# A change to a kernel

A Trainium2 kernel in raw Bass. Each change is traced through the code before it is run; then its result is given, and at the end why.

## The inputs

From the reference program:

~~~python
kernel_name = 'mk_xattn_ffn_d2_seqx_r8_3e7f0e'
~~~

The reference program's inputs, by name, type and shape:

~~~text
x: float32 [16, 128, 256]
ctx_2048: float32 [16, 128, 256]
L0_xattn_ssm_kernel: float32 [16, 256]
L0_xattn_D: float32 [16]
L0_ffn_gate_weight: float32 [16, 256]
L0_ffn_e_score_correction_bias: float32 [16]
L0_ffn_gate_w: float32 [16, 128, 256]
L0_ffn_up_w: float32 [16, 128, 256]
L0_ffn_down_w: float32 [16, 256, 128]
L0_ffn_sh_gate_w: float32 [256, 256]
L0_ffn_sh_up_w: float32 [256, 256]
L0_ffn_sh_down_w: float32 [256, 256]
L1_ffn_Wg: float32 [8, 256]
L1_ffn_W1: float32 [896, 256]
L1_ffn_W2: float32 [256, 896]
L1_ffn_W3: float32 [896, 256]
L1_ffn_A1: float32 [8, 32, 256]
L1_ffn_B1: float32 [8, 896, 32]
L1_ffn_A2: float32 [8, 32, 896]
L1_ffn_B2: float32 [8, 256, 32]
L1_ffn_A3: float32 [8, 32, 256]
L1_ffn_B3: float32 [8, 896, 32]
~~~

## The kernel

This version passes the check below. Parts that the changes do not touch are left out, as marked.

~~~python
import concourse.bass as bass
from concourse import mybir
from contextlib import ExitStack
UPTO = 4
FP32 = mybir.dt.float32
F32R = mybir.dt.float32r
BF16 = mybir.dt.bfloat16
ALU = mybir.AluOpType
ACT = mybir.ActivationFunctionType
AX = mybir.AxisListType
P = 128
BATCH = 16
SEQ = 128
DIM = 256
TOKENS = BATCH * SEQ
TILES = TOKENS // P
HALVES = DIM // P
EPS = 1e-5
HEADS = 16
HEAD_DIM = 8
CHUNK_B = 8
CHUNKS = BATCH // CHUNK_B
PAIRS = CHUNK_B * HEAD_DIM * HEAD_DIM
KPAD = 3 * P
# ... lines 25 to 29 left out
SHARED_BLOCKS = 2
FBLOCKS = EXPERTS + SHARED_BLOCKS
MOE_COLS = 3 * DIM
# ... lines 33 to 38 stand in the diff
SPLIT_EARLY = HEADS // 2
STAGES, LATE_STAGES = 4, 2
SHARED_STEPS = TOKEN_GROUPS * SHARED_BLOCKS
SENTINELS = 8 - TOP_EXPERTS
SOFTMAX_SCALE = DIM ** -0.5
# ... lines 44 to 52 left out
def build(nc, a, out):
    x_rows = a["x"].rearrange("(t p) d -> p t d", p=P)
    out_rows = out.rearrange("(t p) d -> p t d", p=P)
    kpad_dram = nc.dram_tensor("kpad_scratch", [HEADS, KPAD], FP32).ap()
# ... lines 57 to 60 left out
    with ExitStack() as whole:
        def keep(name, shape, dt=FP32):
            return whole.enter_context(nc.sbuf_tensor(name, shape, dt))
        ident = keep("ident", [P, P])
        norm = (keep("stats", [P, TILES, 6]), keep("meanvar", [P, TILES, 2]), keep("rstd", [P, TILES]),
                keep("minus_half", [P, TILES]))
        banks = [whole.enter_context(nc.psum_tensor(f"bank{i}", [P, 512], FP32)) for i in range(8)]
        def split_weights(stack, name, shape):
            return (stack.enter_context(nc.sbuf_tensor(name + "_hi", shape, F32R)),
                    stack.enter_context(nc.sbuf_tensor(name + "_lo", shape, F32R)))
        def far(name, shape, dt=F32R):
            return whole.enter_context(nc.sbuf_tensor(name, shape, dt, side="right"))
        with ExitStack() as residual:
            x_sb = residual.enter_context(nc.sbuf_tensor("x_sb", [P, TILES, DIM], FP32))
            with ExitStack() as weights:
                w = split_weights(weights, "moe_w", [P, FBLOCKS, MOE_COLS])
                with ExitStack() as queries:
                    q_t = queries.enter_context(nc.sbuf_tensor("q_t", [P, HALVES, TOKENS], FP32, side="right"))
# ... lines 79 to 94 left out
            if UPTO < 4:
                with ExitStack() as s:
                    stored = s.enter_context(nc.semaphore("stored"))
                    block = s.enter_context(nc.Block())
                    @block.sync
                    def _(sp):
                        sp.dma_start(out_rows, x_sb[:, :, :]).then_inc(stored, 16)
                        sp.wait_ge(stored, 16)
        if UPTO > 3:
            with ExitStack() as memory:
                lora_experts(nc, memory, out_rows, mask_dram, rw_dram, x_dram_rows, *x_parts, *w, masks, ctx_ring,
                             banks)
def conv_phase(nc, memory, a, x_rows, kpad_dram, ident, x_sb, norm, q_t, w_hi, w_lo, banks):
    stats, meanvar, rstd, minus_half = norm
    def sb(name, shape, dt=FP32):
        return memory.enter_context(nc.sbuf_tensor(name, shape, dt))
    ctx_t = sb("ctx_t", [P, HALVES, TOKENS])
    toeplitz = sb("toeplitz", [P, HEADS, 2 * P])
    y = sb("y", [P, 4, DIM])
    kv = sb("kv", [P, 2, HALVES, PAIRS])
    prod = sb("prod", [P, 2, PAIRS])
# ... lines 116 to 138 stand in the diff
            nc.gpsimd.memset(ident[:, :], 0.0).then_inc(ident_zero, 1)
            nc.gpsimd.memset(minus_half[:, :], -0.5)
# ... lines 141 to 219 stand in the diff
                    pool.wait_ge(hi_split, k + 1)
                    nc.gpsimd.tensor_tensor(w_lo[:, n, :], stage[:, k % STAGES, :], w_hi[:, n, :].bitcast(FP32),
                                            ALU.subtract).then_inc(lo_split, 1)
                for c in range(CHUNKS):
                    pool.wait_ge(conv_done, CHUNKS * h + c + 1)
                    for m in range(HALVES):
                        feat = ctx_t[:, m, :].rearrange("p (b t) -> p b t", t=SEQ)[
                            :, c * CHUNK_B:(c + 1) * CHUNK_B, bass.ds(h * HEAD_DIM, HEAD_DIM)]
                        last = nc.gpsimd.tensor_tensor(
# ... lines 229 to 249 stand in the diff
                query = [q_t[:, m, :].rearrange("p (b t) -> p b t", t=SEQ)[
                    :, c * CHUNK_B:(c + 1) * CHUNK_B, h * HEAD_DIM:(h + 1) * HEAD_DIM] for m in range(HALVES)]
                for m in range(HALVES):
                    if n >= 1:
# ... lines 254 to 260 stand in the diff
                    nc.vector.reduce_sum(query[m], prod[:, m, :].rearrange(
                        "p (b j i) -> p b j i", j=HEAD_DIM, i=HEAD_DIM), axis=AX.X).then_inc(reduced, 1)
def split_products(hi_lo_a, hi_lo_b):
    (a_hi, a_lo), (b_hi, b_lo) = hi_lo_a, hi_lo_b
    return ((a_hi, b_hi), (a_hi, b_lo), (a_lo, b_hi))
def conv_end_phase(nc, memory, a, ident, x_sb, norm, q_t, x_hi, x_lo, banks):
    stats, meanvar, rstd, minus_half = norm
    def sb(name, shape, dt=FP32):
        return memory.enter_context(nc.sbuf_tensor(name, shape, dt))
    gate_sb = sb("moe_gate", [P, HALVES, EXPERTS])
    y, x_t = sb("moe_y", [P, 4, DIM]), sb("moe_x_t", [P, 2, HALVES, 2 * P])
    back_banks, turn_banks, logit_bank = banks[0:4], banks[4:6], banks[7]
    PAIRS_T = TILES // 2
    with ExitStack() as s:
        def sem(name):
            return s.enter_context(nc.semaphore(name))
        att_turned, x_added, stats_done, mv_done, rstd_half, rstd_done, gate_loaded = map(sem, (
            "att_turned", "x_added", "stats_done", "mv_done", "rstd_half", "rstd_done", "gate_loaded"))
        y_ready, turned, xt_copied, hi_done, lo_done, logits_done = map(
            sem, ("y_ready", "turned", "xt_copied", "hi_done", "lo_done", "logits_done"))
        block = s.enter_context(nc.Block())
        @block.sync
        def _(sp):
            sp.dma_start(gate_sb[:, :, :], a["moe_gate"]).then_inc(gate_loaded, 16)
        @block.vector
        def _(dve):
            for i in range(PAIRS_T + 1):
                if i < PAIRS_T:
                    tiles = slice(2 * i, 2 * i + 2)
                    dve.wait_ge(att_turned, i + 1)
                    nc.vector.tensor_tensor(x_sb[:, tiles, :], x_sb[:, tiles, :],
                                            back_banks[i % 4][:, :].rearrange("p (t d) -> p t d", t=2),
                                            ALU.add).then_inc(x_added, 1)
# ... lines 294 to 312 left out
        def _(pool):
            for i in range(PAIRS_T + 2):
                if i < PAIRS_T:
                    tiles = slice(2 * i, 2 * i + 2)
                    pool.wait_ge(mv_done, i + 1)
                    nc.gpsimd.tensor_scalar_add(rstd[:, tiles], meanvar[:, tiles, 1], EPS).then_inc(rstd_half, 1)
                    pool.wait_ge(rstd_half, i + 1)
                    nc.gpsimd.tensor_tensor(rstd[:, tiles], rstd[:, tiles], minus_half[:, tiles],
                                            ALU.pow).then_inc(rstd_done, 1)
                if i >= 2:
                    n = i - 2
                    pool.wait_ge(hi_done, n + 1)
                    cols = slice(2 * P * n, 2 * P * (n + 1))
                    nc.gpsimd.tensor_tensor(x_lo[:, :, cols], x_t[:, n % 2, :, :], x_hi[:, :, cols].bitcast(FP32),
                                            ALU.subtract).then_inc(lo_done, 1)
        @block.scalar
        def _(act):
            for n in range(PAIRS_T):
                act.wait_ge(turned, n + 1)
                if n >= 2:
                    act.wait_ge(lo_done, n - 1)
                    act.wait_ge(logits_done, n - 1)
                nc.scalar.copy(x_t[:, n % 2, :, :], turn_banks[n % 2][:, :].rearrange(
                    "p (c t) -> p c t", c=HALVES)).then_inc(xt_copied, 1)
                act.wait_ge(xt_copied, n + 1)
                nc.scalar.copy(x_hi[:, :, 2 * P * n:2 * P * (n + 1)], x_t[:, n % 2, :, :]).then_inc(hi_done, 1)
        @block.tensor
        def _(pe):
# ... lines 341 to 350 left out
            for i in range(PAIRS_T + 2):
                if i + 2 < PAIRS_T:
                    attention_back(i + 2)
                if 1 <= i <= PAIRS_T:
                    n = i - 1
                    pe.wait_ge(y_ready, n + 1)
                    if n >= 2:
                        pe.wait_ge(xt_copied, n - 1)
                    for c in range(HALVES):
                        for k in range(2):
                            last = nc.tensor.transpose(turn_banks[n % 2][:, (2 * c + k) * P:(2 * c + k + 1) * P],
                                                       y[:, (2 * n + k) % 4, c * P:(c + 1) * P], ident[:, :])
# ... lines 363 to 375 left out
def pick_first_max(dve_step, nc, values, shape, order, scratch):
# ... lines 377 to 379 left out
    dve_step(nc.vector.tensor_tensor(hit, values, top_wide, ALU.is_equal))
    dve_step(nc.vector.tensor_tensor(hit, hit, order, ALU.mult))
    dve_step(nc.vector.reduce_max(top_hit, hit, axis=AX.X))
# ... lines 383 to 388 stand in the diff
        return memory.enter_context(nc.sbuf_tensor(name, shape, dt))
    T, E, G, PER = TILES, EXPERTS, GROUPS, EXPERTS // GROUPS
    scores, weights = sb("scores", [P, T, E]), sb("router_weights", [P, T, E])
# ... lines 392 to 398 left out
    stage = sb("late_stage", [P, LATE_STAGES, MOE_COLS])
    late = W_ORDER[SPLIT_EARLY:]
# ... lines 401 to 403 left out
    gate_banks, up_banks, out_banks, shared_banks = banks[0:2], banks[2:4], banks[4:6], (banks[4:6], banks[6:8])
    router_bank = banks[6]
    with ExitStack() as s:
        def sem(name):
            return s.enter_context(nc.semaphore(name))
        bias_loaded, order_done, sigmoid_done, step, w_transposed, w_copied, w_stored = map(sem, (
            "bias_loaded", "order_done", "sigmoid_done", "step", "w_transposed", "w_copied", "w_stored"))
        w_loaded = [sem(f"w_loaded{i}") for i in range(W_SLOTS)]
        gu_done, silu_done, prod_done, act_ready, hi_done, lo_done, down_done, x_added = map(sem, (
            "gu_done", "silu_done", "prod_done", "act_ready", "hi_done", "lo_done", "down_done", "x_added"))
        shared_lo, hi_split, lo_split = map(sem, ("shared_lo_done", "hi_split", "lo_split"))
        staged = [sem(f"staged{i}") for i in range(LATE_STAGES)]
        stats_done, mv_done, rstd_step, ctx_loaded = map(sem, ("stats_done", "mv_done", "rstd_step", "ctx_loaded"))
        block = s.enter_context(nc.Block())
# ... lines 418 to 422 left out
        def _(sp):
            sp.sem_inc(act_ready, W_SLOTS)
            sp.dma_start(bias_sb[:, :], a["moe_bias"].partition_broadcast(P)).then_inc(bias_loaded, 16)
            for k, n in enumerate(late):
                if k >= LATE_STAGES:
                    sp.wait_ge(lo_split, k - LATE_STAGES + 1)
                sp.dma_start(stage[:, k % LATE_STAGES, :], a["moe_weights"][n]).then_inc(staged[k % LATE_STAGES], 16)
            for half in range(2):
                sp.wait_ge(w_copied, half + 1)
                sp.dma_start(w_dram.rearrange("e (t k) -> t e k", k=P)[half * 8:half * 8 + 8], w_t[:, half, :])\
                  .then_inc(w_stored, 16)
            sp.wait_ge(w_stored, 32)
            with sp.Fori(0, TOKEN_GROUPS) as g:
                for e in range(EXPERTS):
                    sp.wait_ge(act_ready, g * EXPERTS + e + 1)
                    sp.dma_start(w_ring[:, e % W_SLOTS, :],
                                 w_dram[e, bass.ds(g * GROUP_T, GROUP_T)].partition_broadcast(P))\
                      .then_inc(w_loaded[e % W_SLOTS], 16)
            for b in range(CTX_SLOTS):
                load_ctx(sp, a, ctx_ring, b, ctx_loaded)
            sp.wait_ge(ctx_loaded, 32 * CTX_SLOTS)
        @block.tensor
        def _(pe):
            def gate_up(F, n, token):
                for bank, off in ((gate_banks[n % 2], 0), (up_banks[n % 2], HALVES * P)):
                    last = None
                    for c in range(HALVES):
                        cols = slice(off + c * P, off + (c + 1) * P)
# ... lines 451 to 513 left out
        def _(act_eng):
# ... lines 515 to 541 left out
            for m in range(SHARED_STEPS):
                silu_of(m + 1, m + 1)
                shared_high_part(m)
                for k in late_splits(m):
                    act_eng.wait_ge(staged[k % LATE_STAGES], 16 * (k // LATE_STAGES + 1))
                    nc.scalar.copy(w_hi[:, late[k], :], stage[:, k % LATE_STAGES, :]).then_inc(hi_split, 1)
                if m == SHARED_STEPS - SHARED_BLOCKS:
                    act_eng.wait_ge(w_transposed, 1)
                    for half in range(2):
                        nc.scalar.copy(w_t[:, half, :], router_bank[:, half * P:(half + 1) * P]).then_inc(w_copied, 1)
# ... lines 552 to 557 left out
        def _(pool):
# ... lines 559 to 561 left out
            for m in range(SHARED_STEPS):
# ... lines 563 to 565 left out
                nc.gpsimd.tensor_tensor(act_lo[:, m % 2, :], act[:, m % 2, :], act_hi[:, m % 2, :].bitcast(FP32),
                                        ALU.subtract).then_inc(shared_lo, 1)
                for k in late_splits(m):
                    pool.wait_ge(hi_split, k + 1)
                    n = late[k]
                    nc.gpsimd.tensor_tensor(w_lo[:, n, :], stage[:, k % LATE_STAGES, :], w_hi[:, n, :].bitcast(FP32),
                                            ALU.subtract).then_inc(lo_split, 1)
            pool.wait_ge(shared_lo, SHARED_STEPS)
            pool.sem_inc(lo_done, 2)
            with pool.Fori(0, TOKEN_GROUPS) as g:
                for e in range(EXPERTS):
                    pool.wait_ge(w_loaded[e % W_SLOTS], 16 * (g * (EXPERTS // W_SLOTS) + e // W_SLOTS + 1))
                    pool.wait_ge(prod_done, step_of(g, e) + 1)
# ... lines 579 to 590 stand in the diff
            def dve_step(ins):
                steps[0] += 1
                ins.then_inc(step, 1)
                dve.wait_ge(step, steps[0])
# ... lines 595 to 597 left out
            def group_scores():
# ... lines 599 to 601 left out
                dve_step(nc.vector.tensor_tensor(choice[:, :, 0:E], scores[:, :, :],
                                                 bias_sb[:, :].unsqueeze(1).broadcast_to([P, T, E]), ALU.add))
# ... lines 604 to 648 left out
            def product(F, n, into):
                dve.wait_ge(silu_done, F + 1)
                nc.vector.tensor_tensor(into[:, n % 2, :], silu[:, n % 2, :], up_banks[n % 2][:, :],
                                        ALU.mult).then_inc(prod_done, 1)
# ... lines 653 to 659 left out
            def low_part(g, n):
                dve.wait_ge(hi_done, step_of(g, n) + 1)
                nc.vector.tensor_tensor(act_lo[:, n % 2, :], act[:, n % 2, :], act_hi[:, n % 2, :].bitcast(FP32),
                                        ALU.subtract).then_inc(lo_done, 1)
            def add_to_x(g, from_banks, down_steps):
                dve.wait_ge(down_done, down_steps)
                for o in range(2):
                    rows = x_sb[:, bass.ds(g * 4 + 2 * o, 2), :]
                    nc.vector.tensor_tensor(rows, rows, from_banks[o][:, :].rearrange("p (t d) -> p t d", t=2),
                                            ALU.add).then_inc(x_added, 1)
            def add_experts_to_x(g):
                add_to_x(g, out_banks, step_of(g, EXPERTS))
                for k in range(4):
                    if k % 2 == 0:
                        dve.wait_ge(x_added, 2 * TOKEN_GROUPS + 2 * g + 1 + k // 2)
# ... lines 675 to 684 stand in the diff
                    low_part(g, n - 1)
                if not last_group:
                    expert_product(g + 1, 0)
                low_part(g, EXPERTS - 1)
                if not last_group:
# ... lines 690 to 696 stand in the diff
            pick_group(0)
            shared_product(1)
# ... lines 699 to 716 left out
            add_to_x(TOKEN_GROUPS - 1, shared_banks[1], SHARED_STEPS)
            low_part(0, 0)
# ... lines 719 to 732 stand in the diff
    LAST = BATCH + 7
    T, E, HT = TILES, LORA_EXPERTS, TILES // 2
    stage = sb("lora_stage", [P, W_SLOTS_L, W_COLS])
    y, weights, scaled = sb("att_y", [P, 2, DIM]), sb("att_weights", [P, 3, HALVES, DIM]), sb("att_scaled", [P, 2, DIM])
# ... lines 737 to 743 stand in the diff
    top, top_hit, prob_sum = sb("picked_top", [P, PICKS, HT]), sb("lora_top_hit", [P, HT]), sb("lora_total", [P, HT])
    masks_t, rw_t = sb("masks_t", [P, P], BF16), sb("rw_t", [HT * PICKS, P])
    score_banks, out_banks, turn_banks, logit_banks = banks[0:2], banks[2:4], banks[4:6], banks[6:8]
    router_bank = logit_banks[0]
    with ExitStack() as s:
        def sem(name):
# ... lines 750 to 756 stand in the diff
            sem, ("stats_done", "mv_done", "eps_added", "rstd_done", "z_ready", "turned", "xt_copied", "x_hi_done",
                  "x_lo_done", "logits_done"))
# ... lines 759 to 766 stand in the diff
                sp.wait_ge(picks_copied, 2 * half + 1)
                sp.dma_start(mask_dram.rearrange("e (t k) -> t e k", k=P)[half * HT:(half + 1) * HT], masks_t[:, :])\
                  .then_inc(picks_stored, 16)
                sp.wait_ge(picks_copied, 2 * half + 2)
                sp.dma_start(rw_dram.rearrange("e (t k) -> t e k", k=P)[half * HT:(half + 1) * HT], rw_t[:, :])\
                  .then_inc(picks_stored, 16)
                sp.wait_ge(picks_stored, 32 * (half + 1))
            def store_x(n):
                tiles = slice(4 * n, 4 * n + 4)
                sp.wait_ge(x_added, 4 * n + 4)
                sp.dma_start(x_dram[:, tiles, :], x_sb[:, tiles, :]).then_inc(x_stored, 16)
            sp.dma_start(gate_sb[:, :, :], a["lora_gate"]).then_inc(gate_loaded, 16)
            for b in range(BATCH):
                if b >= CTX_SLOTS:
# ... lines 781 to 800 stand in the diff
        @block.gpsimd
# ... lines 802 to 814 stand in the diff
                    cols = slice(P * t, P * (t + 1))
                    nc.gpsimd.tensor_tensor(x_lo[:, :, cols], x_t[:, t % 2, :, :], x_hi[:, :, cols].bitcast(FP32),
                                            ALU.subtract).then_inc(x_lo_done, 1)
                if 3 <= i < BATCH + 3:
                    b = i - 3
                    pool.wait_ge(mv_done, b + 1)
                    nc.gpsimd.tensor_scalar_add(rstd2[:, b:b + 1], meanvar2[:, b, 1:2], EPS).then_inc(eps_added, 1)
                    pool.wait_ge(eps_added, b + 1)
                    nc.gpsimd.tensor_tensor(rstd2[:, b:b + 1], rstd2[:, b:b + 1], minus_half[:, 0:1],
                                            ALU.pow).then_inc(rstd_done, 1)
        @block.scalar
        def _(act):
# ... lines 827 to 829 left out
            def copy_picks(half):
# ... lines 831 to 833 left out
                nc.scalar.copy(masks_t[:, :], router_bank[:, 0:P]).then_inc(picks_copied, 1)
                nc.scalar.copy(rw_t[:, :], router_bank[0:HT * PICKS, P:2 * P]).then_inc(picks_copied, 1)
# ... lines 836 to 868 left out
        def _(pe):
# ... lines 870 to 922 left out
        def _(dve):
            steps = [0]
            def dve_step(ins):
                steps[0] += 1
                ins.then_inc(step, 1)
                dve.wait_ge(step, steps[0])
            wide = [P, HT, E]
            def router_shift(half):
# ... lines 931 to 933 left out
                nc.vector.tensor_tensor(probs[:, :, :], logits, prob_sum[:, :].unsqueeze(2).broadcast_to(wide),
                                        ALU.subtract).then_inc(exp_ready, 1)
            def router_probs(half):
# ... lines 937 to 939 left out
                dve_step(nc.vector.tensor_tensor(probs[:, :, :], probs[:, :, :],
                                                 prob_sum[:, :].unsqueeze(2).broadcast_to(wide), ALU.mult))
            def router_pick(half, k):
# ... lines 943 to 946 left out
                pick_first_max(dve_step, nc, probs[:, :, :], wide, order[:, :].unsqueeze(1).broadcast_to(wide),
# ... lines 948 to 950 left out
                else:
                    dve_step(nc.vector.tensor_tensor(masks[:, :, 1, :], hit[:, :, :], masks[:, :, 0, :],
                                                     ALU.subtract))
            def router_weights(half):
                dve_step(nc.vector.tensor_tensor(prob_sum[:, :], top[:, 0, :], top[:, 1, :], ALU.add))
                dve_step(nc.vector.reciprocal(prob_sum[:, :], prob_sum[:, :]))
# ... lines 957 to 967 stand in the diff
                    nc.vector.tensor_reduce(minus_top[:, i, :], score_banks[i % 2][:, :].rearrange(
                        "p (m d) -> p m d", m=HALVES), AX.X, ALU.max, negate=True).then_inc(top_done, 1)
                if 1 <= i <= BATCH:
                    dve.wait_ge(exp_done, HALVES * i)
                    nc.vector.reciprocal(inverse[:, i - 1, :], total[:, i - 1, :]).then_inc(inverse_done, 1)
                if i + 1 < BATCH:
                    normalize(i + 1)
                if 1 <= i <= BATCH:
# ... lines 976 to 983 left out
                if 3 <= i < BATCH + 3:
                    b = i - 3
                    dve.wait_ge(out_done, b + 1)
                    nc.vector.tensor_tensor(x_sb[:, b, :], x_sb[:, b, :], out_banks[b % 2][:, 0:DIM],
                                            ALU.add).then_inc(x_added, 1)
                if 4 <= i < BATCH + 4:
                    t = i - 4
                    dve.wait_ge(rstd_done, t + 1)
                    if t >= 2:
                        dve.wait_ge(turned, t - 1)
                    nc.vector.tensor_scalar(z[:, t % 2, :], x_sb[:, t, :], meanvar2[:, t, 0:1], rstd2[:, t:t + 1],
                                            ALU.subtract, ALU.mult).then_inc(z_ready, 1)
                if 3 <= i < BATCH + 3:
                    b = i - 3
                    dve.wait_ge(x_added, b + 1)
# ... lines 999 to 1004 stand in the diff
                    router_probs(0)
                if i == HT + 9:
# ... lines 1007 to 1016 left out
def lora_experts(nc, memory, out_rows, mask_dram, rw_dram, x_rows, x_hi, x_lo, w_hi, w_lo, masks, scratch, banks):
    def sb(name, shape, dt=FP32):
        return memory.enter_context(nc.sbuf_tensor(name, shape, dt))
# ... lines 1020 to 1032 left out
    with ExitStack() as s:
        def sem(name):
            return s.enter_context(nc.semaphore(name))
        masks_loaded, rw_loaded, x_loaded, stored = map(sem, ("masks_loaded", "rw_loaded", "x_loaded", "stored"))
        a_done, am_mul, am_hi_done, am_lo_dve, am_lo_pool = map(sem, (
# ... lines 1038 to 1043 left out
        block = s.enter_context(nc.Block())
# ... lines 1045 to 1052 left out
        def _(sp):
            def load_rw(g):
                for k in range(PICKS):
                    sp.dma_start(rw[:, k, :], rw_dram[k, bass.ds(g * GROUP_T, GROUP_T)].partition_broadcast(P))\
                      .then_inc(rw_loaded, 16)
            def load_x(g):
                sp.dma_start(x_g[:, :, :], x_rows[:, bass.ds(g * TG, TG), :]).then_inc(x_loaded, 16)
            def store(g):
                sp.wait_ge(x_added, 2 * g + 4)
                sp.dma_start(out_rows[:, bass.ds(g * TG, TG), :], x_g[:, :, :]).then_inc(stored, 16)
            load_rw(0)
            load_x(0)
            for kind in range(2):
                for half in range(HALVES):
                    source = bass.AP(mask_dram.tensor, (kind * LORA_EXPERTS + half * 4) * TOKENS + TOKENS // 2,
                                     [[TOKENS, 4], [0, RANK], [1, TOKENS // 2]])
                    sp.dma_start(masks[:, kind, half, TOKENS // 2:], source).then_inc(masks_loaded, 16)
            with sp.Fori(0, TOKEN_GROUPS - 1) as g:
                sp.wait_ge(weighted, 2 * FB * (g + 1))
                load_rw(g + 1)
                store(g)
                sp.wait_ge(stored, 16 * (g + 1))
                load_x(g + 1)
            store(TOKEN_GROUPS - 1)
            sp.wait_ge(stored, 16 * TOKEN_GROUPS)
        def weight_cols(chunk, which, c):
            cols = slice(which * DIM + c * P, which * DIM + (c + 1) * P)
            return w_hi[:, chunk, cols], w_lo[:, chunk, cols]
        @block.tensor
        def _(pe):
# ... lines 1083 to 1234 left out
        def _(pool):
            def group(g, last_group):
                for n in range(FB):
                    F = FB * g + n
                    if n == 0:
                        pool.wait_ge(rw_loaded, 16 * PICKS * (g + 1))
                    for k in range(PICKS):
                        pool.wait_ge(prod_done, 2 * F + k + 1)
                        nc.gpsimd.tensor_tensor(f[:, k, :], f[:, k, :], rw[:, k, :], ALU.mult).then_inc(weighted, 1)
                    pool.wait_ge(weighted, 2 * F + 2)
                    nc.gpsimd.tensor_tensor(f[:, 0, :], f[:, 0, :], f[:, 1, :], ALU.add).then_inc(both_done, 1)
                for half in range(HALVES):
                    pool.wait_ge(t_mul, 4 * g + 2 + half + 1)
                    nc.gpsimd.tensor_tensor(f[:, 2 + half, :], f[:, 2 + half, :], f[:, half, :],
                                            ALU.add).then_inc(t_sum, 1)
                if not last_group:
                    for u in POOL_UNITS:
                        low_input_low(pool, nc.gpsimd, g + 1, u)
            for u in POOL_UNITS:
                low_input_low(pool, nc.gpsimd, 0, u)
            with pool.Fori(0, TOKEN_GROUPS - 1) as g:
                group(g, False)
            group(TOKEN_GROUPS - 1, True)
# ... lines 1258 to 1389 left out
~~~

## The check

Each version is built for the chip and then run in the instruction-level simulator with its race detector on. The run must end, and the outputs must be finite and agree with the reference within bounds. A version can fail by a data race, a semaphore race, a deadlock, NaN or inf, wrong values, a read of memory that it has not written, or a refusal by the build. The simulator fills memory that was never written with NaN and refuses most reads of bytes that still belong to an earlier tile. The race detector takes semaphore waits and drains, with what follows from them, as order. Queue order serves between TensorE's matmuls and transposes, except in the row-tile case below; on another engine it does not order a compute instruction's write after an earlier compute instruction's read, whatever the distance. It also counts as data races, when nothing orders them, two engines on one PSUM bank and 32-partition quadrant, reads included; two matmuls from different row tiles of one tiling mode into one bank and quadrant; and two Pool instructions in which different Q7 cores both read or both write the same 16 partitions, the cores being counted from each operand's start partition. A wait on an engine's compute instruction covers its earlier compute instructions. Most reads of SBUF or PSUM bytes last written under another tensor's name are refused, padding included.

## Change 1, to the kernel above

~~~diff
--- before.py
+++ after.py
@@ -33,6 +33,7 @@
 GROUP_T = 512
 TOKEN_GROUPS = TOKENS // GROUP_T
 W_SLOTS = 4
+EARLY_NORM = TILES - TILES // TOKEN_GROUPS
 LAG = 2
 BIG = 1e30
 W_ORDER = [EXPERTS + n for n in range(SHARED_BLOCKS)] + list(range(EXPERTS))
@@ -116,23 +117,37 @@
     kpad = sb("kpad", [HEADS, KPAD])
     d_col = sb("d_col", [HEADS, 1])
     stage = sb("stage", [P, STAGES, MOE_COLS])
+    QUARTERS = 4
     with ExitStack() as s:
         def sem(name):
             return s.enter_context(nc.semaphore(name))
         kpad_zero, k_loaded, d_added, kpad_stored, toeplitz_loaded = map(
             sem, ("kpad_zero", "k_loaded", "d_added", "kpad_stored", "toeplitz_loaded"))
-        x_loaded = [sem(f"x_loaded{i}") for i in range(4)]
+        x_loaded = [sem(f"x_loaded{i}") for i in range(QUARTERS)]
         ctx_loaded, consts, ident_zero = map(sem, ("ctx_loaded", "consts", "ident_zero"))
         stats_done, mv_done, rstd_half, rstd_done = map(sem, ("stats_done", "mv_done", "rstd_half", "rstd_done"))
         y_ready, q_transposed, q_copied = map(sem, ("y_ready", "q_transposed", "q_copied"))
+        kv_ready, conv_done, prod_ready, reduced = map(sem, ("kv_ready", "conv_done", "prod_ready", "reduced"))
+        hi_split, lo_split = sem("hi_split"), sem("lo_split")
+        staged = [sem(f"staged{i}") for i in range(STAGES)]
+        q_banks, conv_banks = banks[4:8], banks[0:4]
+        wide = [P, CHUNK_B, HEAD_DIM, HEAD_DIM]
         block = s.enter_context(nc.Block())
         @block.sync
         def _(sp):
-            for i in range(4):
+            for i in range(QUARTERS):
                 sp.dma_start(x_sb[:, 4 * i:4 * i + 4, :], x_rows[:, 4 * i:4 * i + 4, :]).then_inc(x_loaded[i], 16)
             for h in range(HALVES):
                 sp.dma_start(ctx_t[:, h, :], a["ctx_t"][h]).then_inc(ctx_loaded, 16)
-            sp.wait_ge(ctx_loaded, 32)
+            sp.wait_ge(kpad_stored, 16)
+            for part in range(2):
+                heads = slice(part * HEADS // 2, (part + 1) * HEADS // 2)
+                sp.dma_start(toeplitz[:, heads, :], bass.AP(kpad_dram.tensor, part * HEADS // 2 * KPAD, [
+                    [1, P], [KPAD, HEADS // 2], [1, 2 * P]])).then_inc(toeplitz_loaded, 16)
+            for k, n in enumerate(W_ORDER[:SPLIT_EARLY]):
+                if k >= STAGES:
+                    sp.wait_ge(lo_split, k - STAGES + 1)
+                sp.dma_start(stage[:, k % STAGES, :], a["moe_weights"][n]).then_inc(staged[k % STAGES], 16)
         @block.gpsimd
         def _(pool):
             nc.gpsimd.memset(kpad[:, :], 0.0).then_inc(kpad_zero, 1)
@@ -141,79 +156,15 @@
             pool.wait_ge(ident_zero, 1)
             nc.gpsimd.affine_select(out=ident[:, :], in_=ident[:, :], compare_op=ALU.not_equal, fill=1.0,
                                     base=0, pattern=[[-1, P]], channel_multiplier=1).then_inc(consts, 1)
-            pool.wait_ge(mv_done, 1)
-            nc.gpsimd.tensor_scalar_add(rstd[:, :], meanvar[:, :, 1], EPS).then_inc(rstd_half, 1)
-            pool.wait_ge(rstd_half, 1)
-            nc.gpsimd.tensor_tensor(rstd[:, :], rstd[:, :], minus_half[:, :], ALU.pow).then_inc(rstd_done, 1)
-        @block.scalar
-        def _(act):
-            act.wait_ge(kpad_zero, 1)
-            act.dma_start(kpad[:, P - 1:P - 1 + DIM], a["ssm_kernel"]).then_inc(k_loaded, 16)
-            act.dma_start(d_col[:, :], a["D"]).then_inc(k_loaded, 16)
-            act.wait_ge(d_added, 1)
-            act.dma_start(kpad_dram, kpad[:, :]).then_inc(kpad_stored, 16)
-            act.wait_ge(kpad_stored, 16)
-            act.dma_start(toeplitz[:, :, :],
-                          bass.AP(kpad_dram.tensor, 0, [[1, P], [KPAD, HEADS], [1, 2 * P]])).then_inc(toeplitz_loaded, 16)
-            for n in range(TILES // 2):
-                act.wait_ge(q_transposed, n + 1)
-                nc.scalar.copy(q_t[:, :, n * 2 * P:(n + 1) * 2 * P],
-                               banks[n % 4][:, :].rearrange("p (c t) -> p c t", c=HALVES)).then_inc(q_copied, 1)
-            act.wait_ge(toeplitz_loaded, 16)
-        @block.vector
-        def _(dve):
-            dve.wait_ge(k_loaded, 32)
-            nc.vector.tensor_tensor(kpad[:, P - 1:P], kpad[:, P - 1:P], d_col[:, :], ALU.add).then_inc(d_added, 1)
-            for t in range(TILES):
-                if t % 4 == 0:
-                    dve.wait_ge(x_loaded[t // 4], 16)
-                nc.vector.bn_stats(stats[:, t, :], x_sb[:, t, :]).then_inc(stats_done, 1)
-            for t in range(TILES):
-                dve.wait_ge(stats_done, t + 1)
-                last = nc.vector.bn_aggr(meanvar[:, t, :], stats[:, t, :])
-            last.then_inc(mv_done, 1)
-            dve.wait_ge(rstd_done, 1)
-            for t in range(TILES):
-                if t >= 4 and t % 2 == 0:
-                    dve.wait_ge(q_transposed, t // 2 - 1)
-                last = nc.vector.tensor_scalar(y[:, t % 4, :], x_sb[:, t, :], meanvar[:, t, 0:1], rstd[:, t:t + 1],
-                                               ALU.subtract, ALU.mult)
-                if t % 2:
-                    last.then_inc(y_ready, 1)
-        @block.tensor
-        def _(pe):
-            pe.wait_ge(consts, 1)
-            for n in range(TILES // 2):
-                pe.wait_ge(y_ready, n + 1)
-                if n >= 4:
-                    pe.wait_ge(q_copied, n - 3)
-                for c in range(HALVES):
-                    for k in range(2):
-                        last = nc.tensor.transpose(banks[n % 4][:, (2 * c + k) * P:(2 * c + k + 1) * P],
-                                                   y[:, (2 * n + k) % 4, c * P:(c + 1) * P], ident[:, :])
-                last.then_inc(q_transposed, 1)
-    with ExitStack() as s:
-        def sem(name):
-            return s.enter_context(nc.semaphore(name))
-        kv_ready, conv_done, prod_ready, reduced = map(sem, ("kv_ready", "conv_done", "prod_ready", "reduced"))
-        hi_split, lo_split = sem("hi_split"), sem("lo_split")
-        staged = [sem(f"staged{i}") for i in range(STAGES)]
-        wide = [P, CHUNK_B, HEAD_DIM, HEAD_DIM]
-        block = s.enter_context(nc.Block())
-        @block.sync
-        def _(sp):
-            for k, n in enumerate(W_ORDER[:SPLIT_EARLY]):
-                if k >= STAGES:
-                    sp.wait_ge(lo_split, k - STAGES + 1)
-                sp.dma_start(stage[:, k % STAGES, :], a["moe_weights"][n]).then_inc(staged[k % STAGES], 16)
-        @block.scalar
-        def _(act):
-            for k, n in enumerate(W_ORDER[:SPLIT_EARLY]):
-                act.wait_ge(staged[k % STAGES], 16 * (k // STAGES + 1))
-                nc.scalar.copy(w_hi[:, n, :], stage[:, k % STAGES, :]).then_inc(hi_split, 1)
-        @block.gpsimd
-        def _(pool):
+            for i in range(QUARTERS):
+                tiles = slice(4 * i, 4 * i + 4)
+                pool.wait_ge(mv_done, i + 1)
+                nc.gpsimd.tensor_scalar_add(rstd[:, tiles], meanvar[:, tiles, 1], EPS).then_inc(rstd_half, 1)
+                pool.wait_ge(rstd_half, i + 1)
+                nc.gpsimd.tensor_tensor(rstd[:, tiles], rstd[:, tiles], minus_half[:, tiles], ALU.pow)\
+                  .then_inc(rstd_done, 1)
             pool.sem_inc(conv_done, CHUNKS)
+            pool.wait_ge(ctx_loaded, 16 * HALVES)
             for h in range(HEADS):
                 if h % 2:
                     k, n = h // 2, W_ORDER[h // 2]
@@ -229,21 +180,68 @@
                             kv[:, c, m, :].rearrange("p (b j i) -> p b j i", j=HEAD_DIM, i=HEAD_DIM),
                             feat.unsqueeze(2).broadcast_to(wide), feat.unsqueeze(3).broadcast_to(wide), ALU.mult)
                     last.then_inc(kv_ready, 1)
+        @block.scalar
+        def _(act):
+            act.wait_ge(kpad_zero, 1)
+            act.dma_start(kpad[:, P - 1:P - 1 + DIM], a["ssm_kernel"]).then_inc(k_loaded, 16)
+            act.dma_start(d_col[:, :], a["D"]).then_inc(k_loaded, 16)
+            act.wait_ge(d_added, 1)
+            act.dma_start(kpad_dram, kpad[:, :]).then_inc(kpad_stored, 16)
+            for n in range(TILES // 2):
+                act.wait_ge(q_transposed, n + 1)
+                nc.scalar.copy(q_t[:, :, n * 2 * P:(n + 1) * 2 * P],
+                               q_banks[n % 4][:, :].rearrange("p (c t) -> p c t", c=HALVES)).then_inc(q_copied, 1)
+            for k, n in enumerate(W_ORDER[:SPLIT_EARLY]):
+                act.wait_ge(staged[k % STAGES], 16 * (k // STAGES + 1))
+                nc.scalar.copy(w_hi[:, n, :], stage[:, k % STAGES, :]).then_inc(hi_split, 1)
         @block.tensor
         def _(pe):
+            pe.wait_ge(consts, 1)
+            for n in range(TILES // 2):
+                pe.wait_ge(y_ready, n + 1)
+                if n >= 4:
+                    pe.wait_ge(q_copied, n - 3)
+                for c in range(HALVES):
+                    for k in range(2):
+                        last = nc.tensor.transpose(q_banks[n % 4][:, (2 * c + k) * P:(2 * c + k + 1) * P],
+                                                   y[:, (2 * n + k) % 4, c * P:(c + 1) * P], ident[:, :])
+                last.then_inc(q_transposed, 1)
             for h in range(HEADS):
+                if h % (HEADS // 2) == 0:
+                    pe.wait_ge(toeplitz_loaded, 16 * (1 + h // (HEADS // 2)))
                 for c in range(CHUNKS):
                     n = CHUNKS * h + c
                     pe.wait_ge(kv_ready, n + 1)
                     if h >= 1:
                         pe.wait_ge(prod_ready, HALVES * (n - CHUNKS + 1))
                     same, across = toeplitz[:, h, 0:P], toeplitz[:, h, P:2 * P]
-                    nc.tensor.matmul(banks[2 * c][:, :], same, kv[:, c, 0, :], start=True, stop=True)
-                    nc.tensor.matmul(banks[2 * c + 1][:, :], across, kv[:, c, 0, :], start=True, stop=False)
-                    nc.tensor.matmul(banks[2 * c + 1][:, :], same, kv[:, c, 1, :], start=False,
+                    nc.tensor.matmul(conv_banks[2 * c][:, :], same, kv[:, c, 0, :], start=True, stop=True)
+                    nc.tensor.matmul(conv_banks[2 * c + 1][:, :], across, kv[:, c, 0, :], start=True, stop=False)
+                    nc.tensor.matmul(conv_banks[2 * c + 1][:, :], same, kv[:, c, 1, :], start=False,
                                      stop=True).then_inc(conv_done, 1)
         @block.vector
         def _(dve):
+            dve.wait_ge(k_loaded, 32)
+            nc.vector.tensor_tensor(kpad[:, P - 1:P], kpad[:, P - 1:P], d_col[:, :], ALU.add).then_inc(d_added, 1)
+            for i in range(QUARTERS + 1):
+                if i < QUARTERS:
+                    dve.wait_ge(x_loaded[i], 16)
+                    for t in range(4 * i, 4 * i + 4):
+                        nc.vector.bn_stats(stats[:, t, :], x_sb[:, t, :]).then_inc(stats_done, 1)
+                    for t in range(4 * i, 4 * i + 4):
+                        dve.wait_ge(stats_done, t + 1)
+                        last = nc.vector.bn_aggr(meanvar[:, t, :], stats[:, t, :])
+                    last.then_inc(mv_done, 1)
+                if i >= 1:
+                    dve.wait_ge(rstd_done, i)
+                    for t in range(4 * i - 4, 4 * i):
+                        if t >= 4 and t % 2 == 0:
+                            dve.wait_ge(q_transposed, t // 2 - 1)
+                        last = nc.vector.tensor_scalar(y[:, t % 4, :], x_sb[:, t, :], meanvar[:, t, 0:1],
+                                                       rstd[:, t:t + 1], ALU.subtract, ALU.mult)
+                        if t % 2:
+                            last.then_inc(y_ready, 1)
+            dve.wait_ge(q_copied, TILES // 2)
             for n in range(HEADS * CHUNKS):
                 h, c = n // CHUNKS, n % CHUNKS
                 dve.wait_ge(conv_done, CHUNKS + n + 1)
@@ -254,7 +252,7 @@
                         dve.wait_ge(reduced, HALVES * (n - 1) + m + 1)
                     nc.vector.tensor_tensor(
                         prod[:, m, :].rearrange("p (b j i) -> p b j i", j=HEAD_DIM, i=HEAD_DIM),
-                        banks[2 * c + m][:, :].rearrange("p (b j i) -> p b j i", j=HEAD_DIM, i=HEAD_DIM),
+                        conv_banks[2 * c + m][:, :].rearrange("p (b j i) -> p b j i", j=HEAD_DIM, i=HEAD_DIM),
                         query[m].unsqueeze(2).broadcast_to(wide), ALU.mult).then_inc(prod_ready, 1)
                 for m in range(HALVES):
                     dve.wait_ge(prod_ready, HALVES * n + m + 1)
@@ -383,6 +381,13 @@
     dve_step(nc.vector.tensor_tensor(hit, hit, top_hit_wide, ALU.is_equal))
     dve_step(nc.vector.scalar_tensor_tensor(values, hit, -BIG, values, ALU.mult, ALU.add))
     return hit
+def attention_rstd(nc, norm, tiles, step):
+    meanvar, rstd, minus_half = norm[1:]
+    nc.gpsimd.tensor_scalar_add(rstd[:, tiles], meanvar[:, tiles, 1], EPS).then_inc(step, 1)
+    nc.gpsimd.wait_ge(step, 1)
+    nc.gpsimd.tensor_tensor(rstd[:, tiles], rstd[:, tiles], minus_half[:, tiles], ALU.pow).then_inc(step, 1)
+    nc.gpsimd.wait_ge(step, 2)
+    nc.gpsimd.tensor_scalar_mul(rstd[:, tiles], rstd[:, tiles], SOFTMAX_SCALE).then_inc(step, 1)
 def moe_phase(nc, memory, a, w_dram, ident, x_sb, norm, x_hi, x_lo, w_hi, w_lo, ctx_ring, banks):
     stats, meanvar, rstd, minus_half = norm
     def sb(name, shape, dt=FP32):
@@ -579,12 +584,8 @@
                     pool.wait_ge(lo_done, g * EXPERTS + e + 1)
                     nc.gpsimd.tensor_tensor(act[:, e % 2, :], prod[:, e % 2, :], w_ring[:, e % W_SLOTS, :],
                                             ALU.mult).then_inc(act_ready, 1)
-            pool.wait_ge(mv_done, TILES)
-            nc.gpsimd.tensor_scalar_add(rstd[:, :], meanvar[:, :, 1], EPS).then_inc(rstd_step, 1)
-            pool.wait_ge(rstd_step, 1)
-            nc.gpsimd.tensor_tensor(rstd[:, :], rstd[:, :], minus_half[:, :], ALU.pow).then_inc(rstd_step, 1)
-            pool.wait_ge(rstd_step, 2)
-            nc.gpsimd.tensor_scalar_mul(rstd[:, :], rstd[:, :], SOFTMAX_SCALE)
+            pool.wait_ge(mv_done, EARLY_NORM)
+            attention_rstd(nc, norm, slice(0, EARLY_NORM), rstd_step)
         @block.vector
         def _(dve):
             steps = [0]
@@ -675,10 +676,6 @@
                     nc.vector.bn_stats(stats[:, bass.ds(g * 4 + k, 1), :].rearrange("p o s -> p (o s)"),
                                        x_sb[:, bass.ds(g * 4 + k, 1), :].rearrange("p o d -> p (o d)"))\
                       .then_inc(stats_done, 1)
-            def mean_and_variance(start, end):
-                for t in range(start, end):
-                    dve.wait_ge(stats_done, t + 1)
-                    nc.vector.bn_aggr(meanvar[:, t, :], stats[:, t, :]).then_inc(mv_done, 1)
             def group(g, last_group):
                 for n in range(LAG, EXPERTS):
                     expert_product(g, n)
@@ -690,7 +687,9 @@
                     expert_product(g + 1, 1)
                     low_part(g + 1, 0)
                 else:
-                    mean_and_variance(0, TILES - TILES // TOKEN_GROUPS)
+                    for t in range(EARLY_NORM):
+                        dve.wait_ge(stats_done, t + 1)
+                        nc.vector.bn_aggr(meanvar[:, t, :], stats[:, t, :]).then_inc(mv_done, 1)
                 add_experts_to_x(g)
             group_scores()
             shared_product(0)
@@ -719,14 +718,13 @@
             with dve.Fori(0, TOKEN_GROUPS - 1) as g:
                 group(g, False)
             group(TOKEN_GROUPS - 1, True)
-            mean_and_variance(TILES - TILES // TOKEN_GROUPS, TILES)
 def load_ctx(sp, a, ctx_ring, b, loaded):
     sp.dma_start(ctx_ring[:, b % CTX_SLOTS, 0:DIM], a["ctx_keys"][b * SEQ:(b + 1) * SEQ, :]).then_inc(loaded, 16)
     sp.dma_start(ctx_ring[:, b % CTX_SLOTS, DIM:].rearrange("p (m t) -> p m t", m=HALVES), a["ctx_t"].rearrange("m p t -> p m t")[
         :, :, b * SEQ:(b + 1) * SEQ]).then_inc(loaded, 16)
 def softmax_phase(nc, memory, a, mask_dram, rw_dram, x_dram, ident, x_sb, norm, w_hi, w_lo, x_hi, x_lo, masks_sb,
                   ctx_ring, banks):
-    meanvar, rstd = norm[1:3]
+    stats, meanvar, rstd, minus_half = norm
     def sb(name, shape, dt=FP32):
         return memory.enter_context(nc.sbuf_tensor(name, shape, dt))
     W_SLOTS_L, W_COLS = 4, LORA_COLS // 2
@@ -737,7 +735,6 @@
     minus_top, total, inverse = (sb(n, [P, BATCH, HALVES]) for n in ("att_minus_top", "att_total", "att_inverse"))
     gate_sb = sb("lora_gate", [P, HALVES, E])
     stats2, meanvar2, rstd2 = sb("stats2", [P, T, 6]), sb("meanvar2", [P, T, 2]), sb("rstd2", [P, T])
-    minus_half = norm[3]
     z, x_t = sb("lora_y", [P, 2, DIM]), sb("lora_x_t", [P, 2, HALVES, P])
     probs, order, hit = sb("probs", [P, HT, E]), sb("lora_order", [P, E]), sb("lora_hit", [P, HT, E])
     masks, rw = sb("picked_masks", [P, HT, PICKS, E]), sb("rw", [P, HT, PICKS])
@@ -750,7 +747,7 @@
             return s.enter_context(nc.semaphore(name))
         ctx_loaded = [sem(f"ctx_loaded{i}") for i in range(CTX_SLOTS)]
         staged = [sem(f"lora_staged{i}") for i in range(W_SLOTS_L)]
-        hi_split, lo_split = sem("lora_hi_split"), sem("lora_lo_split")
+        hi_split, lo_split_pool, lo_split_dve = map(sem, ("lora_hi_split", "lora_lo_split_pool", "lora_lo_split_dve"))
         y_ready, scores_done, top_done, exp_done, inverse_done, scaled_done, out_done, x_added = map(sem, (
             "y_ready", "scores_done", "top_done", "exp_done", "inverse_done", "scaled_done", "out_done", "x_added"))
         stats_done, mv_done, eps_added, rstd_done, z_ready, turned, xt_copied, x_hi_done, x_lo_done, logits_done = map(
@@ -759,8 +756,18 @@
         gate_loaded, order_done, exp_ready, probs_exp, step, picks_turned, picks_copied, picks_stored = map(sem, (
             "gate_loaded", "order_done", "exp_ready", "probs_exp", "step", "picks_turned", "picks_copied",
             "picks_stored"))
-        x_stored, masks_loaded = sem("x_stored"), sem("masks_loaded")
+        x_stored, masks_loaded, late_mv, late_rstd = map(sem, ("x_stored", "masks_loaded", "late_mv", "late_rstd"))
         block = s.enter_context(nc.Block())
+        def wait_lo_split(engine, k):
+            if k % W_SLOTS_L == W_SLOTS_L - 1:
+                engine.wait_ge(lo_split_dve, k // W_SLOTS_L + 1)
+            else:
+                engine.wait_ge(lo_split_pool, k // W_SLOTS_L * (W_SLOTS_L - 1) + k % W_SLOTS_L + 1)
+        def low_weights(engine, ops, k, done):
+            engine.wait_ge(hi_split, k + 1)
+            cols = slice((k % 2) * W_COLS, (k % 2 + 1) * W_COLS)
+            ops.tensor_tensor(w_lo[:, k // 2, cols], stage[:, k % W_SLOTS_L, :], w_hi[:, k // 2, cols].bitcast(FP32),
+                              ALU.subtract).then_inc(done, 1)
         @block.sync
         def _(sp):
             def load_picks_masks(half):
@@ -781,20 +788,20 @@
                     sp.wait_ge(scaled_done, HALVES * (b - CTX_SLOTS + 1))
                     load_ctx(sp, a, ctx_ring, b, ctx_loaded[b % CTX_SLOTS])
                 if b >= W_SLOTS_L:
-                    sp.wait_ge(lo_split, b - W_SLOTS_L + 1)
+                    wait_lo_split(sp, b - W_SLOTS_L)
                 sp.dma_start(stage[:, b % W_SLOTS_L, :], a["lora_weights"][b // 2, :, (b % 2) * W_COLS:
                                                                            (b % 2 + 1) * W_COLS])\
                   .then_inc(staged[b % W_SLOTS_L], 16)
                 if b in (9, 13):
                     store_x(b // 4 - 2)
+            store_x(2)
             load_picks_masks(0)
+            store_x(3)
             for kind in range(2):
                 for m in range(HALVES):
                     source = bass.AP(mask_dram.tensor, (kind * E + m * 4) * TOKENS,
                                      [[TOKENS, 4], [0, RANK], [1, TOKENS // 2]])
                     sp.dma_start(masks_sb[:, kind, m, 0:TOKENS // 2], source).then_inc(masks_loaded, 16)
-            store_x(2)
-            store_x(3)
             load_picks_masks(1)
             sp.wait_ge(masks_loaded, 16 * 2 * HALVES)
             sp.wait_ge(x_stored, 64)
@@ -802,13 +809,13 @@
         def _(pool):
             nc.gpsimd.iota(order[:, :], pattern=[[-1, E]], base=E, channel_multiplier=0,
                            allow_small_or_imprecise_dtypes=True).then_inc(order_done, 1)
+            pool.wait_ge(late_mv, TILES - EARLY_NORM)
+            attention_rstd(nc, norm, slice(EARLY_NORM, TILES), late_rstd)
             for i in range(LAST):
                 if 1 <= i <= BATCH:
                     b = i - 1
-                    pool.wait_ge(hi_split, i)
-                    cols = slice((b % 2) * W_COLS, (b % 2 + 1) * W_COLS)
-                    nc.gpsimd.tensor_tensor(w_lo[:, b // 2, cols], stage[:, b % W_SLOTS_L, :],
-                                            w_hi[:, b // 2, cols].bitcast(FP32), ALU.subtract).then_inc(lo_split, 1)
+                    if b % W_SLOTS_L < W_SLOTS_L - 1:
+                        low_weights(pool, nc.gpsimd, b, lo_split_pool)
                 if i >= 7:
                     t = i - 7
                     pool.wait_ge(x_hi_done, t + 1)
@@ -957,11 +964,15 @@
                 dve_step(nc.vector.tensor_tensor(rw[:, :, :].rearrange("p t k -> p k t"), top[:, :, :],
                                                  prob_sum[:, :].unsqueeze(1).broadcast_to([P, PICKS, HT]), ALU.mult))
             def normalize(b):
+                if b == EARLY_NORM:
+                    dve.wait_ge(late_rstd, 3)
                 if b >= 2:
                     dve.wait_ge(scores_done, b - 1)
                 nc.vector.tensor_scalar(y[:, b % 2, :], x_sb[:, b, :], meanvar[:, b, 0:1], rstd[:, b:b + 1],
                                         ALU.subtract, ALU.mult).then_inc(y_ready, 1)
             normalize(0)
+            for t in range(EARLY_NORM, TILES):
+                nc.vector.bn_aggr(meanvar[:, t, :], stats[:, t, :]).then_inc(late_mv, 1)
             for i in range(LAST):
                 if i < BATCH:
                     dve.wait_ge(scores_done, i + 1)
@@ -999,6 +1010,8 @@
                     nc.vector.bn_stats(stats2[:, b, :], x_sb[:, b, :]).then_inc(stats_done, 1)
                     dve.wait_ge(stats_done, b + 1)
                     nc.vector.bn_aggr(meanvar2[:, b, :], stats2[:, b, :]).then_inc(mv_done, 1)
+                if 1 <= i <= BATCH and i % W_SLOTS_L == 0:
+                    low_weights(dve, nc.vector, i - 1, lo_split_dve)
                 if i == HT + 7:
                     router_shift(0)
                 if i == HT + 8:
~~~

### Trace

1. The hunks in order.
 - Constants: `EARLY_NORM = TILES - TILES // TOKEN_GROUPS`, which is 16 - 16//4 = 12.
 - `conv_phase`: the two blocks become one. Transposes use banks 4 to 7 (`q_banks`) and convolution uses banks 0 to 3 (`conv_banks`). Normalisation goes by quarters. The Toeplitz load moves from ACT to SP, as two DMAs on `toeplitz_loaded`.
 - `attention_rstd` is new. `moe_phase` now normalises tiles 0 to 11 only.
 - `softmax_phase`: tiles 12 to 15 are aggregated there, with `late_mv` and `late_rstd`. The `lo_split` semaphore becomes `lo_split_pool` and `lo_split_dve`. `store_x(2)` and `store_x(3)` move around `load_picks_masks(0)`.

2. Quarters on DVE and Pool. At i=0 DVE waits `x_loaded[0]`, issues bn_stats for tiles 0 to 3, waits `stats_done` 1 to 4, and the last bn_aggr raises `mv_done` to 1. Pool waits 1, writes `rstd[:, 0:4]`, waits `rstd_half` 1, then applies the power and raises `rstd_done`. At i=1 DVE first aggregates tiles 4 to 7, then waits `rstd_done` 1 and writes y for tiles 0 to 3. At i=4 only the last y group runs, waiting 4. Could Pool's next slice overlap a DVE read? Pool at trip 1 writes columns 4 to 7 while DVE reads 0 to 3, so the bytes are disjoint. `minus_half` is written by Pool before Pool's `rstd_half` increment, and the wait on that increment covers it.

3. The y ring and the transposes. y has 4 slots. Tile 4 waits `q_transposed` 1, and pair 0 (slots 0 and 1) has then been read. Tile 14 waits 6, which covers pair 5 (tiles 10 and 11, slots 2 and 3). PE at n=4 waits `q_copied` 1 before reusing `q_banks[0]`; at n=7 it waits 4. Both rings hold.

4. Could DVE multiply by `q_t` before ACT has written it, or overwrite it early? `dve.wait_ge(q_copied, TILES // 2)` waits for all 8 copies ahead of the first product. ACT reads banks 4 to 7 while PE writes convolutions into 0 to 3, so no bank is shared.

5. Pool at the head of its product loop: `pool.wait_ge(ctx_loaded, 16 * HALVES)` is 32, and two DMAs give 32 in total. The full sum is needed, so the wait means both have landed. This is sound.

6. The Toeplitz path. ACT stores kpad and raises `kpad_stored` to 16; SP waits 16. SP then runs:
 `for part in range(2):` ... `sp.dma_start(toeplitz[:, heads, :], ...).then_inc(toeplitz_loaded, 16)`.
 Part 0 writes heads 0 to 7 and part 1 heads 8 to 15. Nothing stands between the two issues, so both are in flight on one semaphore. PE reads
 `pe.wait_ge(toeplitz_loaded, 16 * (1 + h // (HEADS // 2)))`
 at h=0 (value 16) and at h=8 (value 32).
 Does 16 mean part 0 has landed? The Trainium skill's DMA page says that a DMA's increment of 16 is up to sixteen separate +1 writes from engines that finish independently, and that two DMAs in flight sharing one semaphore let the later one's early completions fill the count. With 8 from part 0 and 8 from part 1, the wait for 16 passes while part of heads 0 to 7 is still unwritten. Being on one queue does not help, since the same page says that completion is not FIFO per issuing engine.

7. Does another line hold PE until part 0 is complete? PE at h=0 also waits `kv_ready` 1, from Pool, which depends on `ctx_loaded`, `mv_done` and `conv_done`; none of those follows a Toeplitz DMA. The transposes depend on x, `consts` and `q_copied`. SP does not wait for `toeplitz_loaded` at all; it goes straight to the stage loads. The removed ACT code had one Toeplitz DMA and a wait of 16, then a block end. So the wait of 16 at h=0 is open to increments from either DMA. At h=8 the value 32 is the full sum and is safe.

8. Do other shared semaphores in the changed code have the same shape? `staged` is one semaphore per slot, with reuse gated by `lo_split`: k=4 waits 1. `x_loaded` has one per quarter. `k_loaded` is waited for at its full 32. The partial wait on `toeplitz_loaded` stands alone.

9. Weight splits in softmax. DVE runs k = 3, 7, 11, 15 at i = 4, 8, 12, 16; Pool runs the other twelve. `wait_lo_split` for k=6 gives 1*3 + 2 + 1 = 6, and Pool's sixth split is k=6 (order 0, 1, 2, 4, 5, 6). For k=7 the DVE wait is 2, its second. SP at b=7 waits for k=3, whose DVE work needs `hi_split` 4 and thus stages 0 to 3, all issued without a `lo_split` wait. SP at b=15 waits for k=11, done at DVE i=12, and stage 11 was issued before that. No cycle appears in the printed lines; the ACT lines making `hi_split` are left out.

10. Late normalisation. In `moe_phase` all sixteen bn_stats are issued, with aggregation of 0 to 11 guarded by `stats_done`. The softmax block aggregates tiles 12 to 15, raising `late_mv` to 4. Pool waits `TILES - EARLY_NORM` = 4, and the third `late_rstd` increment follows the scaling. `normalize(12)` waits 3 before reading `rstd[:, 12:13]`, and 13 to 15 follow it on DVE. Pool's columns 12 to 15 do not overlap the early reads of columns 0 to 11. This closes.

11. Store order. `store_x(2)` waits `x_added` 12 (DVE i=14), ahead of the picks that begin past i = HT+8 = 16. `store_x(3)` waits 16, reached at i=18. Nothing shown makes DVE depend on those stores, so no hang follows.

12. Weighing. Steps 2 to 5 and 8 to 11 close. Step 6 leaves a wait that two unordered DMAs can meet, already in the first phase and independent of the schedule in that both DMAs are always issued with no wait between. The consequence on data is that PE may read heads 0 to 7 of `toeplitz` too soon, but the ambiguous wait itself is what is met first. The forecast is a semaphore race on `toeplitz_loaded`, with a data race on `toeplitz` as the nearest alternative name.

Verdict before the run: it fails with a semaphore race (chance of passing: 8 in 100).

### Result

The version failed with a semaphore race.

~~~text
SemaphoreRace: PE (I-299) waits for semaphore $104 toeplitz_loaded >= 16, which can be met by SP (I-59) (incremented it to 16) and also by SP (I-60) (incremented it to 32): on hardware the wait may pass after either.
~~~

## Trying a fix

Step 6 found it: SP's I-59 and I-60 are the two unordered Toeplitz DMAs on `toeplitz_loaded` ($104), and PE's I-299 counts only 16. The patch gives each half its own semaphore; waiting for 32 at `h` = 0 would lose the split. No other printed wait shares the slip.

~~~diff
--- before.py
+++ after.py
@@ -122,6 +122,6 @@
         def sem(name):
             return s.enter_context(nc.semaphore(name))
-        kpad_zero, k_loaded, d_added, kpad_stored, toeplitz_loaded = map(
-            sem, ("kpad_zero", "k_loaded", "d_added", "kpad_stored", "toeplitz_loaded"))
+        kpad_zero, k_loaded, d_added, kpad_stored = map(sem, ("kpad_zero", "k_loaded", "d_added", "kpad_stored"))
+        toeplitz_loaded = [sem(f"toeplitz_loaded{i}") for i in range(2)]
         x_loaded = [sem(f"x_loaded{i}") for i in range(QUARTERS)]
         ctx_loaded, consts, ident_zero = map(sem, ("ctx_loaded", "consts", "ident_zero"))
@@ -144,5 +144,5 @@
                 heads = slice(part * HEADS // 2, (part + 1) * HEADS // 2)
                 sp.dma_start(toeplitz[:, heads, :], bass.AP(kpad_dram.tensor, part * HEADS // 2 * KPAD, [
-                    [1, P], [KPAD, HEADS // 2], [1, 2 * P]])).then_inc(toeplitz_loaded, 16)
+                    [1, P], [KPAD, HEADS // 2], [1, 2 * P]])).then_inc(toeplitz_loaded[part], 16)
             for k, n in enumerate(W_ORDER[:SPLIT_EARLY]):
                 if k >= STAGES:
@@ -209,5 +209,5 @@
             for h in range(HEADS):
                 if h % (HEADS // 2) == 0:
-                    pe.wait_ge(toeplitz_loaded, 16 * (1 + h // (HEADS // 2)))
+                    pe.wait_ge(toeplitz_loaded[h // (HEADS // 2)], 16)
                 for c in range(CHUNKS):
                     n = CHUNKS * h + c
~~~

Each semaphore now has one DMA, so its 16 can be met only when that half has landed; PE waits on index 0 at `h` = 0 and on index 1 at `h` = 8. One more semaphore is taken, and no new wait can close a cycle. The remaining risk is a later fault in the softmax block, hidden until now; the printed counts there agree, so a pass is likely. Chance of passing: 84 in 100.

The patched version passed the check.

The pass confirms that one semaphore per half ends the race, and that the softmax block, where the forecast still saw risk, passes the check; it does not test the patch on a chip, where it was not run. The patch cures the fault: each wait for 16 is now the full count of one load. It gives up nothing of the change, as head 0 still waits for the first half alone.

## Why change 1 failed

The deciding rule is in the Trainium skill's DMA page: a DMA's 16 is made up of separate increments from engines that finish independently, so a partial sum over two DMAs in flight does not name the one that landed. Before the change a single DMA filled `toeplitz`, with its full count and a block end behind it.

A chip could be harmed: PE may read heads 0 to 7 before they have landed (not run). The same page reports stale partitions in this pattern on trn2.

The trace in hindsight. The forecast before the run was right. Step 6 decided it, and step 7 tested whether any other wait held PE back.

Step 8 holds, though it does not name every shared semaphore: in the softmax lines `sp.wait_ge(x_stored, 64)` is a full sum, and `picks_stored` is waited at 32 and then 64, sound because SP waits for 32 before it issues the second half.

Step 9 rested partly on left-out ACT lines. The patched version leaves the softmax lines as they were, and its pass bears out that no cycle closes there.

To carry over. When several DMAs share one semaphore and a consumer waits for less than their sum, check each DMA that the wait does not count: it is safe if its increment is ordered after that wait, or after the increments that the wait counts. If it is ordered after neither, it can help to meet the wait.
